# Shorter first phase of expert tiles: tile split, planning tables, spare-row tail and the closing schedule of the MoE part

A Trainium2 kernel in raw Bass, reviewed for correctness before it was run.

## The reference

~~~python
import numpy as np
import jax
import jax.numpy as jnp
def _softmax(x, axis=-1):
    return jax.nn.softmax(x, axis=axis)
def _gelu(x):
    return jax.nn.gelu(x, approximate=True)
def _silu(x):
    return jax.nn.silu(x)
def _sigmoid(x):
    return jax.nn.sigmoid(x)
def _layernorm(x, axis=-1, eps=1e-05):
    m = jnp.mean(x, axis=axis, keepdims=True)
    v = jnp.var(x, axis=axis, keepdims=True)
    return (x - m) / jnp.sqrt(v + eps)
def _scatter_add(tgt, idx, src, axis=0):
    return tgt.at[idx].add(src)
def _segment_sum(src, seg, n):
    return jax.ops.segment_sum(src, seg, n)
kernel_name = 'mk_xattn_ffn_d1_seqx_r4_b990bf'
def setup_inputs(seed: int=0):
    np.random.seed(seed)
    _w = jnp.asarray
    def _rec_inputs():
        import jax
        import jax.numpy as jnp
        _rk = jax.random.key(seed)
        x = -0.000125 + 0.9999 * jax.random.normal(jax.random.fold_in(_rk, 1), (4, 512, 512), jnp.float32)
        _lenS = 512 - jax.random.randint(jax.random.fold_in(_rk, 7), (4,), 0, max(1, 512 // 4) + 1, jnp.int32)
        _lenS2 = 1024 - jax.random.randint(jax.random.fold_in(_rk, 8), (4,), 0, max(1, 1024 // 4) + 1, jnp.int32)
        _ctx_2048P = jax.random.normal(jax.random.fold_in(_rk, 11), (4, 16, 512), jnp.float32)
        _ctx_2048c = jax.random.dirichlet(jax.random.fold_in(_rk, 511), 0.3 * jnp.ones((16,), jnp.float32), (4, 1024))
        _ctx_2048t = jnp.einsum('bsk,bkd->bsd', _ctx_2048c, _ctx_2048P)
        _ctx_2048t = _ctx_2048t * jax.lax.rsqrt(jnp.mean(jnp.square(_ctx_2048t)) + 1e-12) * 0.953939
        ctx_2048 = -1.52775e-05 + 0.999936 * (_ctx_2048t + 0.3 * jax.random.normal(jax.random.fold_in(_rk, 611), (4, 1024, 512), jnp.float32))
        return (x, ctx_2048)
    x, ctx_2048 = _rec_inputs()
    def _L0_xattn_setup():
        import jax, jax.numpy as jnp
        import numpy as np
        EPS = 1e-06
        NUM_HEADS = 16
        def _feature_map(x):
            return jnp.where(x > 0, x + 1.0, jnp.exp(x))
        key = jax.random.key(seed)
        ks = jax.random.split(key, 7)
        B, L, S, D = (4, 1024, 1024, 512)
        sc = 1.0 / np.sqrt(D)
        return {'query': jax.random.normal(ks[0], (B, L, D), jnp.float32), 'kv': jax.random.normal(ks[1], (B, S, D), jnp.float32), 'Wq': jax.random.normal(ks[2], (D, D), jnp.float32) * sc, 'Wg': jax.random.normal(ks[3], (D, D), jnp.float32) * sc, 'bg': jnp.ones((D,), jnp.float32), 'Wkv': jax.random.normal(ks[4], (2 * D, D), jnp.float32) * sc, 'Wo': jax.random.normal(ks[5], (D, D), jnp.float32) * sc}
    _L0_xattn_all = _L0_xattn_setup()
    _L0_xattn_in = {k: v for k, v in _L0_xattn_all.items() if k in ('Wq', 'Wg', 'bg', 'Wkv', 'Wo')}
    del _L0_xattn_all
    def _L0_ffn_setup():
        import jax, jax.numpy as jnp
        import numpy as np
        K_TOP = 2
        key = jax.random.key(seed)
        k0, k1, k2 = jax.random.split(key, 3)
        B, S, D, E, F = (4, 512, 512, 8, 512)
        x = jax.random.normal(k0, (B, S, D), dtype=jnp.float32)
        Wr = jax.random.normal(k1, (D, E), dtype=jnp.float32) * 0.02
        We = jax.random.normal(k2, (E, D, F), dtype=jnp.float32) * 0.02
        be = jnp.zeros((E, F), dtype=jnp.float32)
        return {'x': x, 'Wr': Wr, 'We': We, 'be': be}
    _L0_ffn_all = _L0_ffn_setup()
    _L0_ffn_in = {k: v for k, v in _L0_ffn_all.items() if k in ('Wr', 'We', 'be')}
    del _L0_ffn_all
    return {'x': x, 'ctx_2048': ctx_2048, 'L0_xattn_Wq': _L0_xattn_in['Wq'], 'L0_xattn_Wg': _L0_xattn_in['Wg'], 'L0_xattn_bg': _L0_xattn_in['bg'], 'L0_xattn_Wkv': _L0_xattn_in['Wkv'], 'L0_xattn_Wo': _L0_xattn_in['Wo'], 'L0_ffn_Wr': _L0_ffn_in['Wr'], 'L0_ffn_We': _L0_ffn_in['We'], 'L0_ffn_be': _L0_ffn_in['be']}
def reference(x, ctx_2048, L0_xattn_Wq, L0_xattn_Wg, L0_xattn_bg, L0_xattn_Wkv, L0_xattn_Wo, L0_ffn_Wr, L0_ffn_We, L0_ffn_be):
    import jax
    import jax.numpy as jnp
    def _L0_xattn_ref(query, kv, Wq, Wg, bg, Wkv, Wo):
        import jax, jax.numpy as jnp
        import numpy as np
        EPS = 1e-06
        NUM_HEADS = 16
        def _feature_map(x):
            return jnp.where(x > 0, x + 1.0, jnp.exp(x))
        B, L, D = query.shape
        S = kv.shape[1]
        H = NUM_HEADS
        hd = D // H
        q = query @ Wq.T
        gate = jax.nn.sigmoid(query @ Wg.T + bg)
        kvp = kv @ Wkv.T
        k, v = jnp.split(kvp, 2, axis=-1)
        q = _feature_map(q.reshape(B, L, H, hd).transpose(0, 2, 1, 3))
        k = _feature_map(k.reshape(B, S, H, hd).transpose(0, 2, 1, 3))
        v = v.reshape(B, S, H, hd).transpose(0, 2, 1, 3)
        kv_summary = jnp.einsum('bhsd,bhse->bhde', k, v)
        k_sum = k.sum(axis=-2)
        z = 1.0 / (jnp.einsum('bhld,bhd->bhl', q, k_sum)[..., None] + EPS)
        attn = jnp.einsum('bhld,bhde->bhle', q, kv_summary) * z
        attn = attn.transpose(0, 2, 1, 3).reshape(B, L, D)
        out = attn * gate @ Wo.T
        return out
    def _L0_ffn_ref(x, Wr, We, be):
        import jax, jax.numpy as jnp
        import numpy as np
        K_TOP = 2
        logits = jnp.einsum('bsd,de->bse', x, Wr)
        w, sel = jax.lax.top_k(logits, K_TOP)
        w = jax.nn.softmax(w, axis=-1)
        E = We.shape[0]
        gate = jnp.einsum('bsk,bske->bse', w, jax.nn.one_hot(sel, E, dtype=w.dtype))
        out = jnp.zeros(x.shape[:2] + (We.shape[2],), dtype=x.dtype)
        for e in range(E):
            out = out + gate[..., e:e + 1] * (jnp.einsum('bsd,df->bsf', x, We[e]) + be[e])
        return out
    x = x + _L0_xattn_ref(_layernorm(x, axis=-1), ctx_2048, L0_xattn_Wq, L0_xattn_Wg, L0_xattn_bg, L0_xattn_Wkv, L0_xattn_Wo)
    x = x + _L0_ffn_ref(_layernorm(x, axis=-1), L0_ffn_Wr, L0_ffn_We, L0_ffn_be)
    return x
_drawn_inputs = setup_inputs
def setup_inputs(seed=0):
    import zlib
    import numpy as np
    out = dict(_drawn_inputs(seed))
    spreads = {'L0_xattn_bg': (1.0, 0.2), 'L0_ffn_be': (0.0, 0.1)}
    factors = {}
    for name, (base, spread) in spreads.items():
        noise = np.random.default_rng([zlib.crc32(name.encode()), seed]).standard_normal(out[name].shape)
        drawn = base * np.exp(spread * noise) if base else spread * noise
        out[name] = jnp.asarray(drawn.astype(out[name].dtype))
    for name, factor in factors.items():
        out[name] = (out[name] * factor).astype(out[name].dtype)
    return out
~~~

## The kernel before

This version passed the check below.

Parts that the change does not touch are left out, as marked.

~~~python
from contextlib import ExitStack
import concourse.bass as bass
from concourse import mybir
F32 = mybir.dt.float32
F32R = mybir.dt.float32r
BF16 = mybir.dt.bfloat16
U32 = mybir.dt.uint32
I32 = mybir.dt.int32
ALU = mybir.AluOpType
ACT = mybir.ActivationFunctionType
AX_X = mybir.AxisListType.X
P = 128
HEADS = 16
ATTN_EPS = 1e-6
NORM_EPS = 1e-5
def xattn_moe_kernel(nc, x, ctx_in, wq_t, wg_t, bg, wkv_t, wo_t, wr, we, be, out):
    B, L, D = x.shape
    S = ctx_in.shape[1]
    E = we.shape[0]
    KT = D // P
    ST = S // P
    TT = L // P
    G = D // P
    HG = HEADS // G
    HD = D // HEADS
    CW = P + HG
    HC = HD + 1
    assert L == D == 512 and ST == 8 and TT == KT == 4 and E == 8
    W = D + 2 * E
    GATES, TOKEN, PADDED = D, D + E, D + E + 1
    ROWS = B * L + P
    PAIRS = 2 * B * L
    M0 = (2 * (B - 1) * L - E * (P - 1) + P - 1) // P
    M_ALL = PAIRS // P + E - 1
    M1 = M_ALL - M0
    STEPS = B * L // P
    assert M0 == 17 and M_ALL == 39
    XS, YS = 4, 4
    xs_dram = nc.dram_tensor("xs", [E * ROWS + YS * P, W], F32, kind="Internal").ap()
    wx_dram = nc.dram_tensor("we_halves", [E, P, 2 * KT * D], F32, kind="Internal").ap()
    out_rows = out.rearrange("b l d -> (b l) d")
    with ExitStack() as stack:
        def sb(name, shape, dt=F32):
            return stack.enter_context(nc.sbuf_tensor(name, shape, dt))
        def sem(name):
            return stack.enter_context(nc.semaphore(name))
        R = sb("R", [P, 2 * E, KT, D], F32R)
        WK, WV, WQ, WG, WO = range(5)
        W_AT = [2, 4, 6, 8, 12]
        def w_hi(n):
            return R[:, W_AT[n], :, :]
        def w_lo(n):
            return R[:, W_AT[n] + 1, :, :]
        xT_hi, xT_lo = R[:, 10, :, :], R[:, 11, :, :]
        ctxT_hi = R[:, 14, 0:2, :].rearrange("p s (k c) -> p s k c", k=KT)
        ctxT_lo = R[:, 14, 2:4, :].rearrange("p s (k c) -> p s k c", k=KT)
        agT_hi = R[:, 15, 0:2, :].rearrange("p s (k c) -> p s k c", k=KT)
        agT_lo = R[:, 15, 2:4, :].rearrange("p s (k c) -> p s k c", k=KT)
        aux = sb("aux", [P, 4, D], F32R)
        xsT_hi = aux[:, 0:2, :].rearrange("p s (k c) -> p s k c", k=KT)
        xsT_lo = aux[:, 2:4, :].rearrange("p s (k c) -> p s k c", k=KT)
        wraw = sb("wraw", [P, 2, KT, D])
        w_raw = [wraw[:, 0, :, :], wraw[:, 1, :, :]]
        x_raw = wraw[:, 1, :, :]
        e_raw = wraw[:, 0, :, :]
        BUF = 4 * D + G * 2 * CW + 2 * D
        buf = sb("buf", [P, BUF])
        ctx_raw = buf[:, 0:4 * D].rearrange("p (s t d) -> p s t d", s=2, t=2)
        vones = buf[:, 4 * D:4 * D + 2 * G * CW].rearrange("p (s g c) -> p s g c", s=2, g=HEADS)
        expk = buf[:, 4 * D + 2 * G * CW:BUF].rearrange("p (s d) -> p s d", s=2)
        expq = expk
        xs_raw = buf[:, 0:XS * W].rearrange("p (s c) -> p s c", s=XS)
        be_all = wraw[:, :, :, :].rearrange("p s t d -> p (s t) d")
        khat = sb("khat", [P, 2, D])
        y_sb = [khat[:, 0, :], khat[:, 1, :], expk[:, 0, :], expk[:, 1, :]]
        kvbd = sb("kvbd", [P, G, CW])
        zeros = sb("zeros", [P, W])
        bias = sb("bias", [P, D])
        num = sb("num", [P, 2, W])
        qhat = sb("qhat", [P, G, L])
        x2T = qhat[:, :, :].rearrange("p t (k c) -> p t k c", k=KT)
        gate = sb("gate", [P, TT, D])
        x2 = gate
        w_raw += [gate[:, :, :], qhat[:, :, :], w_raw[0]]
        normed = sb("normed", [P, 2, W])
        rows = [normed[:, 0, :], normed[:, 1, :], num[:, 0, :], num[:, 1, :]]
        xn = [r[:, 0:D] for r in rows]
        ident = sb("ident", [P, P])
        before = sb("before", [P, P], BF16)
        ones = sb("ones", [P, P], BF16)
        full = [num[:, 0, 0:P], num[:, 0, P:2 * P]]
        mask = sb("mask", [P, CW])
        wr_sb = sb("wr_sb", [P, KT, E])
        iota8 = sb("iota8", [P, E])
        iota_t = sb("iota_t", [P, M1])
        free_rows = sb("free_rows", [P, -(-M1 // YS), YS])
        free_row = free_rows[:, :, :].rearrange("p a s -> p (a s)")[:, 0:M1]
        spare = sb("spare", [P, YS, 2 * E])
        steps = sb("steps", [P, STEPS])
        token = sb("token", [P, 2])
        token_b = sb("token_b", [P, 2], BF16)
        place_p = sb("place_p", [P, P], BF16)
        below = sb("below", [P, E, E])
        stats = sb("stats", [P, 6])
        mv = sb("mv", [P, 2, TT, 2])
        rstd = sb("rstd", [P, 2, TT])
        mhalf = sb("mhalf", [P, TT])
        shift = sb("shift", [P, 2, TT])
        den = sb("den", [P, 2, HEADS])
        z = sb("z", [P, 2, HEADS])
        lg = sb("lg", [P, E])
        top = sb("top", [P, E])
        gap = sb("gap", [P, 1])
        egap = sb("egap", [P, 1])
        total = sb("total", [P, 1])
        idx8 = sb("idx8", [P, E], U32)
        idf = sb("idf", [P, TT, E])
        both = sb("both", [P, 2, 2, E])
        gate_1 = sb("gate_1", [P, E])
        early = sb("early", [P, 2, E])
        early_members = sb("early_members", [P, 2, E], BF16)
        early_run = sb("early_run", [P, E])
        member_place = sb("member_place", [P, 2, E])
        list_place = sb("list_place", [P, 2, E])
        pad_token = sb("pad_token", [P, E])
        members = sb("members", [P, 2, E], BF16)
        w_top = sb("w_top", [P, 2])
        pos = sb("pos", [P, E])
        prod = sb("prod", [P, 2, E])
        rank_t = sb("rank_t", [P, 2])
        run = sb("run", [P, E])
        xidx = sb("xidx", [P, TT, 2], U32)
        w_sel = sb("w_sel", [P, 2 * YS])
        out_idx = sb("out_idx", [P, 2 * YS], U32)
        used = sb("used", [P, 1 + E])
        shift_e = sb("shift_e", [P, E])
# ... lines 137 to 141 left out
        tile_b = sb("tile_b", [P, M1])
        tile_expert = sb("tile_expert", [P, M_ALL], I32)
        tile_row = sb("tile_row", [P, M_ALL], I32)
        tile_alone = sb("tile_alone", [P, M_ALL], I32)
        pad_row = sb("pad_row", [P, E], I32)
        tp = [stack.enter_context(nc.psum_tensor(f"tp{i}", [P, KT, P], F32)) for i in range(2)]
        pj = [stack.enter_context(nc.psum_tensor(f"pj{i}", [P, D], F32)) for i in range(4)]
        kvb = [stack.enter_context(nc.psum_tensor(f"kvb{i}", [P, D], F32)) for i in range(2)]
# ... lines 150 to 157 left out
        scattered = [sem(f"scattered{i}") for i in range(TT)]
        padded, ends_known = sem("padded"), sem("ends_known")
        xs_loaded = [sem(f"xs_loaded{i}") for i in range(XS)]
        added = [sem(f"added{i}") for i in range(YS)]
        paid, y_scaled = sem("paid"), sem("y_scaled")
        kept, pads_marked, pads_found = sem("kept"), sem("pads_marked"), sem("pads_found")
# ... lines 164 to 166 left out
        N_CONSTS = 11 + 2 + 2 * TT + 2
# ... lines 168 to 174 left out
        PER = {
# ... lines 176 to 182 left out
        SEMS = {name: sem(name) for name in PER}
        def nth(name, b, i):
            return (b + 1) * PER[name] + i + 1
        MOE = {name: sem(name) for name in ("t_m", "h_m", "l_m", "m_done", "y_copied")}
        def mth(m):
            return m + 3
        KEYS = []
# ... lines 190 to 200 left out
        QUERIES = [("Q", "", g) for g in range(G)]
        QUERIES += [("G", "", 0), ("A", "", 0), ("G", "", 1), ("A", "", 1), ("T", "a", 0), ("G", "", 2), ("A", "", 2),
                    ("T", "a", 1), ("O", "", 0), ("G", "", 3), ("A", "", 3), ("T", "a", 2), ("O", "", 1), ("T", "a", 3),
                    ("O", "", 2), ("T", "c", 0), ("O", "", 3)]
        TP_USES, PJ_USES = [], []
        for step, kind, i in KEYS + QUERIES:
            if step == "T":
                TP_USES.append(("h_z", i, -1) if kind == "z" else ("l_" + kind, i, 0))
            else:
                PJ_USES += {"P": [("expk" if kind == "k" else "v_copied", i, 0)], "L": [("logit_copied", i, -1)],
                            "K": [("ranked", i, -1)], "KV": [], "Q": [("expq", i, 0)], "G": [("biased", i, 0)],
                            "A": [("ag", i, 0)] * 2, "O": [("x2", i, 0)]}[step]
        TP_USES = TP_USES[-1:] + TP_USES[:-1]
        assert TP_USES[0] == ("l_c", 0, 0) and len(TP_USES) % 2 == 0 and len(PJ_USES) % 4 == 0
        def place(uses, name, i, second=0):
            return [use[:2] for use in uses].index((name, i)) + second
        def tp_bank(name, i):
            return tp[place(TP_USES, name, i) % 2]
        def halves(kind, i):
            if kind == "x":
                return xT_hi[:, :, i * P:(i + 1) * P], xT_lo[:, :, i * P:(i + 1) * P]
            hi, lo = (ctxT_hi, ctxT_lo) if kind == "c" else (agT_hi, agT_lo)
            return hi[:, i % 2, :, :], lo[:, i % 2, :, :]
        def pj_bank(name, i, second=0):
            return pj[place(PJ_USES, name, i, second) % 4]
        CHUNKS = {}
        for step, kind, i in KEYS:
            if step in ("L", "K") or kind == "z":
                CHUNKS[step, i] = 2 * KT + len(CHUNKS)
        assert len(CHUNKS) == 3 * KT
        def chunk_loaded(u):
            return w_loaded[u if u < 2 * KT else 2 * KT + u // KT - 2]
        def tiles(m):
            return [("T", "m", m + 1), ("M", "", m)]
        START = tiles(0) + [("T", "z", 0), ("T", "z", 1)] + tiles(1) + [("L", "", 0), ("T", "z", 2)] + tiles(2)
        START += [("L", "", 1), ("T", "z", 3)] + tiles(3) + [("K", "", 0)] + tiles(4) + [("L", "", 2)] + tiles(5)
        START += [("K", "", 1)] + tiles(6) + [("L", "", 3)] + tiles(7) + [("K", "", 2)] + tiles(8) + [("K", "", 3)]
        for m in range(9, M_ALL):
            START += tiles(m) + ([("C", "", 0)] if m == M0 - 2 else [])
        START.remove(("T", "m", M_ALL))
        block = stack.enter_context(nc.Block())
        @block.sync
        def _(sp):
            srcs = [wkv_t[:, 0:D], wkv_t[:, D:2 * D], wq_t, wg_t, wo_t]
            def load_w_chunks(n):
                for k in range(KT):
                    sp.dma_start(w_raw[n][:, k, :], srcs[n][k * P:(k + 1) * P, :]).then_inc(chunk_loaded(KT * n + k), 16)
            def load_w(n):
                sp.dma_start(w_raw[n], srcs[n].rearrange("(k p) d -> p k d", p=P)).then_inc(chunk_loaded(KT * n), 16)
            def ctx_pair(b, j):
                sp.wait_ge(SEMS["t_c"], nth("t_c", b, 2 * j - 3))
                sp.dma_start(ctx_raw[:, j % 2, :, :],
                             ctx_in[b, 2 * j * P:(2 * j + 2) * P, :].rearrange("(t p) d -> p t d", p=P)).then_inc(ctx_loaded[j % 2], 16)
            def store_x2(b):
                sp.wait_ge(SEMS["x2"], nth("x2", b, TT - 1))
                sp.dma_start(out_rows[bass.ds(b * L, L), :].rearrange("(t p) d -> p t d", p=P), x2[:, :, :]).then_inc(x2_stored, 16)
            def load_x(b):
                sp.dma_start(x_raw, x[b, :, :].rearrange("(t p) d -> p t d", p=P)).then_inc(x_loaded, 16)
            sp.dma_start(ctx_raw[:, 0, 0, :], ctx_in[0, 0:P, :]).then_inc(ctx_first, 16)
            load_w_chunks(WK)
            sp.dma_start(ctx_raw[:, 0, 1, :], ctx_in[0, P:2 * P, :]).then_inc(ctx_loaded[0], 16)
            load_w_chunks(WV)
            sp.dma_start(wr_sb[:, :, :], wr.rearrange("(k p) e -> p k e", p=P)).then_inc(small_loaded, 16)
            sp.dma_start(bias[:, :], bg.rearrange("(a d) -> a d", a=1).broadcast_to((P, D))).then_inc(small_loaded, 16)
            load_w(WQ)
            ctx_pair(0, 1)
            load_w(WG)
            sp.wait_ge(w_low, KT)
            load_w(WO)
            sp.wait_ge(w_low, 2 * KT)
            load_x(0)
            ctx_pair(0, 2)
            ctx_pair(0, 3)
            with sp.Fori(0, B - 1) as b:
                ctx_pair(b + 1, 0)
                ctx_pair(b + 1, 1)
                store_x2(b)
                load_x(b + 1)
                ctx_pair(b + 1, 2)
                ctx_pair(b + 1, 3)
            def load_tile(m):
                row = sp.value_load(tile_row[0:1, m:m + 1], min_val=0, max_val=E * ROWS + (YS - 1) * P)
                if m >= XS:
                    sp.wait_ge(MOE["t_m"], mth(m - XS))
                    sp.wait_ge(paid, m - XS + 1)
                sp.dma_start(xs_raw[:, m % XS, :], xs_dram[bass.ds(row, P), :]).then_inc(xs_loaded[m % XS], 16)
            def load_halves(e):
                sp.wait_ge(wx_stored, 16 * 2 * e)
                sp.wait_ge(we_ready, 16 * e)
                sp.dma_start(R[:, 2 * e:2 * e + 2, :, :].rearrange("p a k d -> p (a k d)").bitcast(F32), wx_dram[e, :, :]).then_inc(we_ready, 16)
            sp.wait_ge(SEMS["k"], nth("k", B - 1, ST - 1))
            load_halves(1)
            sp.wait_ge(SEMS["v"], nth("v", B - 1, ST - 1))
            load_halves(2)
            sp.wait_ge(wx_stored, 16 * 2 * (E - 1))
            sp.dma_start(be_all[:, 0:4, :], be[0:4, :].rearrange("(a e) d -> a e d", a=1).broadcast_to((P, 4, D))).then_inc(be_loaded, 16)
            sp.wait_ge(SEMS["q"], nth("q", B - 1, G - 1))
            load_halves(3)
            sp.wait_ge(consts, N_CONSTS)
            sp.dma_start(xs_dram[E * ROWS:E * ROWS + YS * P, D:W].rearrange("(s p) c -> p s c", p=P), spare[:, :, :]).then_inc(padded, 16)
            sp.wait_ge(planned, 1)
            for t in range(TT):
                sp.wait_ge(scattered[t], 32 * (B - 1))
            for m in range(XS):
                load_tile(m)
            sp.wait_ge(SEMS["g"], nth("g", B - 1, TT - 1))
            load_halves(4)
            load_halves(5)
            load_tile(XS)
            store_x2(B - 1)
            sp.wait_ge(SEMS["wo"], nth("wo", B - 1, TT - 1))
            load_halves(6)
            load_tile(XS + 1)
            load_halves(7)
            for m in range(XS + 2, M0 - 3):
                load_tile(m)
            sp.wait_ge(ends_known, 1)
            for m in range(M0 - 3, M0):
                for e in range(3 * (m - M0 + 3), min(3 * (m - M0 + 4), E)):
                    row = sp.value_load(pad_row[0:1, e:e + 1], min_val=0, max_val=E * ROWS - P)
                    sp.dma_start(xs_dram[bass.ds(row, P), :], zeros[:, :]).then_inc(padded, 16)
                load_tile(m)
            for s in range(YS):
                sp.wait_ge(added[s], 16)
            sp.wait_ge(padded, 16 * E + 16)
            sp.wait_ge(planned, 2)
            for t in range(TT):
                sp.wait_ge(scattered[t], 32 * B)
            for m in range(M0, M_ALL):
                load_tile(m)
        @block.gpsimd
        def _(pool):
            for name in ("scale_x", "scale_x2"):
                pool.sem_inc(SEMS[name], PER[name])
            pool.sem_inc(x2_stored, 16)
# ... lines 336 to 362 left out
            nc.gpsimd.iota(iota_t[:, :], pattern=[[1, M1]], base=0, channel_multiplier=0,
                           allow_small_or_imprecise_dtypes=True).then_inc(consts, 1)
            nc.gpsimd.iota(free_rows[:, :, :], pattern=[[0, -(-M1 // YS)], [P, YS]], base=E * ROWS, channel_multiplier=0,
                           allow_small_or_imprecise_dtypes=True).then_inc(consts, 1)
            link(nc.gpsimd.memset(spare[:, :, :], 0.0))
            nc.gpsimd.iota(spare[:, :, E:E + 1], pattern=[[P, YS], [0, 1]], base=0, channel_multiplier=1,
                           allow_small_or_imprecise_dtypes=True).then_inc(consts, 1)
            nc.gpsimd.iota(steps[:, :], pattern=[[P, STEPS]], base=0, channel_multiplier=0,
# ... lines 371 to 389 left out
            def scatter(b, t):
                pool.wait_ge(SEMS["slot"], nth("slot", b, t))
                passed()
                for j in range(2):
                    nc.gpsimd.indirect_dma_start(out=xs_dram[:, :], out_offset=bass.IndirectOffsetOnAxis(ap=xidx[:, t, j:j + 1], axis=0),
                                                 in_=rows[t], in_offset=None).then_inc(scattered[t], 16)
            def scale(k, t0, n, name, b, i):
# ... lines 397 to 430 left out
            pool.wait_ge(zeroed, 1)
            for s in range(YS):
                pool.dma_start(xs_dram[bass.ds(E * ROWS + s * P, P), 0:D], zeros[:, 0:D]).then_inc(added[s], 16)
            pool.wait_ge(w_low, 2 * KT)
            pool.wait_ge(consts, N_CONSTS)
# ... lines 436 to 449 left out
            with pool.Fori(0, B - 1) as b:
# ... lines 451 to 465 left out
                cut_to_dram(2 * b + 3, 1)
                assert n_step[0] == start + per
            n_step[:] = [start + per * (B - 1), 0, 0]
            last = B - 1
            for t in range(TT):
                scale(1, t, 1, "_x2", last, t)
            def add_rows(m):
                slot = m % YS
                if m == 0:
                    pool.wait_ge(x2_stored, 16 * B)
                if m == M0:
                    pool.wait_ge(x2_stored, 16 * B + 16)
                pool.wait_ge(y_scaled, m + 1)
                if m >= 1:
                    alone = pool.value_load(tile_alone[0:1, m:m + 1], min_val=0, max_val=16)
                    for d in range(1, min(m, YS - 1) + 1):
                        pool.wait_ge(added[(m - d) % YS], alone + 16 * ((m - d) // YS + 1))
                passed()
                nc.gpsimd.indirect_dma_start(out=out_rows[:, :], out_offset=bass.IndirectOffsetOnAxis(ap=out_idx[:, m % (2 * YS):m % (2 * YS) + 1], axis=0),
                                             in_=y_sb[slot], in_offset=None, compute_op=ALU.add).then_inc(added[slot], 16)
            for step, kind, i in START:
                if step == "M":
                    if i == M0 + 2:
                        pool.wait_ge(planned, 2)
                    if i >= 2:
                        add_rows(i - 2)
                elif step == "K":
                    scatter(last, i)
            add_rows(M_ALL - 2)
            add_rows(M_ALL - 1)
            for s in range(YS):
                pool.wait_ge(added[s], 16 * ((M_ALL - 1 - s) // YS + 2))
        @block.scalar
        def _(act):
# ... lines 500 to 514 left out
            LAST = B - 1
# ... lines 516 to 533 left out
            def keys(b, before_):
                for step, kind, i in KEYS:
                    if before_ is None and (step, i) in CHUNKS and kind in ("", "z"):
                        high_w(CHUNKS[step, i])
                    elif step == "T":
                        high(kind, b if kind != "z" else before_, i)
                    elif step == "P" and kind == "k":
                        act.wait_ge(SEMS["k"], nth("k", b, i))
                        act.wait_ge(SEMS["kv"], nth("kv", b, i - 2))
# ... lines 543 to 545 left out
                    elif step == "P":
                        act.wait_ge(SEMS["v"], nth("v", b, i))
                        act.wait_ge(SEMS["kv"], nth("kv", b, i - 2))
                        nc.scalar.copy(vones[:, i % 2, :, 0:HD], pj_bank("v_copied", i)[:, :].rearrange("p (g c) -> p g c", g=HEADS)).then_inc(SEMS["v_copied"], 1)
                        if i == 0 and before_ is not None:
                            norm_x2(before_, TT - 1)
                        if i in (4, 5):
# ... lines 553 to 558 left out
            def queries(b):
                for step, kind, i in QUERIES:
                    if step == "T" and kind == "c":
                        if b is LAST:
                            high_m(0, 0)
# ... lines 564 to 572 left out
                    elif step == "G":
                        act.wait_ge(SEMS["biased"], nth("biased", b, i))
                        nc.scalar.activation(gate[:, i, :], gate[:, i, :], ACT.Tanh, scale=0.5).then_inc(SEMS["gate"], 1)
                    elif step == "O" and i >= 1:
                        if b is LAST:
                            bias_in(i - 1)
# ... lines 579 to 599 left out
            def scale_y(m):
                act.wait_ge(MOE["y_copied"], mth(m))
                nc.scalar.activation(y_sb[m % YS], y_sb[m % YS], ACT.Identity, scale=w_sel[:, m % (2 * YS):m % (2 * YS) + 1]).then_inc(y_scaled, 1)
            for step, kind, i in START:
                if step == "T" and kind == "m":
                    high_m(i, i % 2)
                elif step == "T":
# ... lines 607 to 613 left out
                elif step == "L":
                    exp_gap(LAST, i)
            scale_y(M_ALL - 1)
        @block.vector
        def _(dve):
# ... lines 619 to 634 left out
            LAST = B - 1
# ... lines 636 to 673 left out
            def rank_two(b, t, bank):
# ... lines 675 to 680 left out
                link(nc.vector.tensor_reduce(rank_t[:, :], prod[:, :, :], AX_X, ALU.add))
                nc.vector.scalar_tensor_tensor(xidx[:, t, :], idf[:, t, 0:2], float(ROWS), rank_t[:, :], ALU.mult, ALU.add).then_inc(SEMS["slot"], 1)
                dve.wait_ge(SEMS["slot"], nth("slot", b, t))
                if b == 0 and t < 2:
                    nc.vector.tensor_copy(early[:, t, :], pos[:, :])
                    nc.vector.tensor_copy(early_members[:, t, :], members[:, t, :])
                    nc.vector.tensor_copy(early_run[:, :], run[:, :]).then_inc(kept, 1)
                    dve.wait_ge(kept, t + 1)
            def keys(b, before_):
                for step, kind, i in KEYS:
                    if before_ is None and (step, i) in CHUNKS and kind in ("", "z"):
                        low_w(CHUNKS[step, i])
                    elif step == "T" and kind != "z":
                        low(kind, b, i)
                    elif step == "P" and kind == "k":
                        dve.wait_ge(SEMS["expk"], nth("expk", b, i))
                        nc.vector.scalar_tensor_tensor(khat[:, i % 2, :], expk[:, i % 2, :], 1.0, khat[:, i % 2, :],
# ... lines 698 to 729 left out
            def residual(b, t):
# ... lines 731 to 736 left out
                centre(1, t, 1, "mean_x2")
            def queries(b, planning=()):
                for step, kind, i in QUERIES:
                    if step == "T" and kind == "c":
                        if b is LAST:
                            low_m(0, 0)
# ... lines 743 to 747 left out
                    elif step == "Q":
                        dve.wait_ge(SEMS["expq"], nth("expq", b, i))
                        nc.vector.scalar_tensor_tensor(qhat[:, i, :], expq[:, i % 2, :], 1.0, qhat[:, i, :],
                                                       ALU.min, ALU.add).then_inc(SEMS["qhat"], 1)
                        next(planning, None) if b is LAST else None
                    elif step == "G":
                        if i == 0:
# ... lines 755 to 763 left out
            def pay(m):
                e = dve.value_load(tile_expert[0:1, m:m + 1], min_val=0, max_val=E - 1)
                chosen[m] = e
                n = m % (2 * YS)
                row = xs_raw[:, m % XS, :]
                nc.vector.tensor_scalar(w_sel[:, n:n + 1], row[:, bass.ds(e + GATES, 1)], 1.0, None, ALU.mult)
# ... lines 770 to 794 left out
            def plan_full(tmp):
                count_tiles(tmp, 1, STEPS * (B - 1) // B, ALU.is_ge)
                first_tiles(tmp)
                link(nc.vector.tensor_scalar(used[:, 1:1 + E], tb[:, :], -1.0, float(M0), ALU.mult, ALU.add))
                link(nc.vector.scalar_tensor_tensor(used[:, 1:1 + E], used[:, 1:1 + E], 0.0, nt[:, 1:1 + E], ALU.max, ALU.min))
                yield
                tiles_of(tmp, 0, M0, iota_t)
                nc.vector.tensor_scalar(tile_alone[:, 0:M0], tile_t[:, 0:M0], 0.0, 16.0, ALU.is_equal, ALU.mult)
                yield
                link(nc.vector.tensor_scalar(tile_b[:, 0:M0], tile_e[:, 0:M0], float(ROWS), None, ALU.mult))
                nc.vector.scalar_tensor_tensor(tile_row[:, 0:M0], tile_t[:, 0:M0], float(P), tile_b[:, 0:M0], ALU.mult, ALU.add).then_inc(planned, 1)
                dve.wait_ge(planned, 1)
            def plan_rest(tmp):
                at = 2 * M1 * E
                iota_r, tile_u, tile_o = [tmp[:, at + i * M1:at + i * M1 + M1] for i in range(3)]
                shift_r, crowded = tmp[:, at + 3 * M1:at + 3 * M1 + E], tmp[:, at + 3 * M1 + E:at + 3 * M1 + 2 * E + 1]
                nc.vector.scalar_tensor_tensor(pad_row[:, :], iota8[:, :], float(ROWS), run[:, :], ALU.mult, ALU.add).then_inc(ends_known, 1)
                count_tiles(tmp, 0, STEPS, ALU.is_gt)
                link(nc.vector.tensor_tensor(nt[:, 1:1 + E], nt[:, 1:1 + E], used[:, 1:1 + E], ALU.subtract))
# ... lines 814 to 822 left out
                yield
                big, more = tiles_of(tmp, M0, M1, iota_r)
                link(nc.vector.tensor_tensor(more, big, over(shift_r[:, :], M1), ALU.mult))
                link(nc.vector.tensor_reduce(tile_u[:, :], more, AX_X, ALU.add))
                link(nc.vector.tensor_scalar(tile_t[:, :], tile_t[:, :], 0.0, 16.0, ALU.is_equal, ALU.mult))
                link(nc.vector.tensor_tensor(tile_u[:, :], tile_u[:, :], tile_t[:, :], ALU.max))
                link(nc.vector.tensor_scalar(tile_t[:, :], iota_t[:, :], 0.0, 16.0, ALU.is_equal, ALU.mult))
                link(nc.vector.tensor_tensor(tile_alone[:, M0:M_ALL], tile_u[:, :], tile_t[:, :], ALU.max))
                yield
                link(nc.vector.tensor_tensor(more, big, over(shift_e[:, :], M1), ALU.mult))
                link(nc.vector.tensor_reduce(tile_o[:, :], more, AX_X, ALU.add))
                link(nc.vector.tensor_tensor(tile_t[:, :], iota_r[:, :], tile_o[:, :], ALU.add))
                link(nc.vector.tensor_scalar(tile_e[:, :], tile_e[:, :], float(ROWS), None, ALU.mult))
                link(nc.vector.scalar_tensor_tensor(tile_b[:, :], tile_t[:, :], float(P), tile_e[:, :], ALU.mult, ALU.add))
                link(nc.vector.scalar_tensor_tensor(tile_t[:, :], iota_r[:, :], 0.0, free_row[:, :], ALU.is_lt, ALU.mult))
                nc.vector.tensor_tensor(tile_row[:, M0:M_ALL], tile_b[:, :], tile_t[:, :], ALU.max).then_inc(planned, 1)
                dve.wait_ge(planned, 2)
            def mark_pads():
# ... lines 841 to 849 left out
                for t in range(2):
                    for e in range(E):
                        last = nc.vector.tensor_scalar(marks[:, t, e, :], place_p[:, :], list_place[:, t, e:e + 1], None, ALU.is_equal)
                    last.then_inc(pads_marked, 1)
                    yield
            def find_pads(bank):
                dve.wait_ge(pads_found, 1)
                link(nc.vector.tensor_copy(list_place[:, 0, :], bank[:, 0:E]))
                nc.vector.tensor_tensor(pad_token[:, :], bank[:, E:2 * E], list_place[:, 0, :], ALU.add).then_inc(pads_found, 1)
                dve.wait_ge(pads_found, 2)
            low_w(0)
            low("c", 0, 0)
            for u in range(1, 2 * KT):
                low_w(u)
            dve.wait_ge(small_loaded, 32)
            dve.wait_ge(consts, N_CONSTS)
            keys(0, None)
            for b in range(B - 1):
                queries(b)
                keys(b + 1, b)
            queries(B - 1, plan_full(khat[:, 0, :]))
            def copy_y(m):
                dve.wait_ge(MOE["m_done"], mth(m))
                if m == 0:
                    dve.wait_ge(be_loaded, 16 * (1 + TT))
                if m >= YS:
                    dve.wait_ge(added[m % YS], 16 * (m // YS + 1))
                nc.vector.tensor_tensor(y_sb[m % YS], pj[m % 2][:, :], be_all[:, bass.ds(chosen[m], 1), :].rearrange("p a d -> p (a d)"), ALU.add).then_inc(MOE["y_copied"], 1)
            planning, marking = plan_rest(bias[:, :]), mark_pads()
            for step, kind, i in START:
                if step == "T" and kind == "m":
                    low_m(i, i % 2)
                    pay(i)
                elif step == "M":
                    copy_y(i)
                    if 9 <= i < 12:
                        next(planning, None)
                    if 12 <= i < 15:
                        next(marking, None)
                elif step == "L":
                    pick_two(LAST, i, pj[2 + i % 2])
                elif step == "K":
                    rank_two(LAST, i, pj[2 + i % 2])
                elif step == "C":
                    find_pads(pj[2])
        @block.tensor
        def _(pe):
            for name in ("t_c", "t_x", "t_a", "t_z", "k", "v", "kv", "q", "g", "at", "wo", "logit", "prefix"):
                pe.sem_inc(SEMS[name], PER[name])
            for name in ("t_m", "m_done"):
                pe.sem_inc(MOE[name], 2)
            pe.wait_ge(pool_step, 3)
            LAST = B - 1
            def free(uses, banks, b, name, i, second=0):
                n = place(uses, name, i, second)
                b = b - uses[n][2]
                was, j, off = uses[n - len(banks)]
                pe.wait_ge(SEMS[was], nth(was, (b if n >= len(banks) else b - 1) + off, j))
                return banks[n % len(banks)]
            def turn(kind, b, i, src, bank=None):
                if bank is None:
                    bank = free(TP_USES, tp, b, "h_z" if kind == "z" else "l_" + kind, i)
                for k in range(KT):
                    last = nc.tensor.transpose(bank[:, k, :], src[:, k * P:(k + 1) * P], ident[:, :])
                last.then_inc(SEMS["t_" + kind], 1)
            def three(bank, s_hi, s_lo, m_hi, m_lo, chunk0=None):
                for k in range(KT):
                    if chunk0 is not None:
                        pe.wait_ge(w_low, chunk0 + k + 1)
                    nc.tensor.matmul(bank[:, :], s_hi(k), m_hi(k), start=(k == 0), stop=False)
                    nc.tensor.matmul(bank[:, :], s_hi(k), m_lo(k), start=False, stop=False)
                    last = nc.tensor.matmul(bank[:, :], s_lo(k), m_hi(k), start=False, stop=(k == KT - 1))
                return last
# ... lines 923 to 939 left out
            def keys(b, before_):
                for step, kind, i in KEYS:
                    if before_ is None and (step, i) in CHUNKS and kind in ("", "z"):
                        continue
                    if step == "T" and kind == "c":
                        turn_c(b, i)
                    elif step == "T" and kind == "x":
                        pe.wait_ge(SEMS["xn"], nth("xn", b, i))
                        turn("x", b, i, xn[i])
# ... lines 949 to 951 left out
                    elif step == "P":
# ... lines 953 to 955 left out
                        three(free(PJ_USES, pj, b, "expk" if kind == "k" else "v_copied", i),
                              lambda k: ctxT_hi[:, i % 2, k, :], lambda k: ctxT_lo[:, i % 2, k, :],
                              lambda k: w_hi(w)[:, k, :], lambda k: w_lo(w)[:, k, :],
                              KT * w if before_ is None and i == 0 else None).then_inc(SEMS[kind], 1)
                    elif step == "L":
                        logits_of(before_, i, free(PJ_USES, pj, before_, "logit_copied", i))
                    elif step == "K":
                        prefix_of(before_, i, free(PJ_USES, pj, before_, "ranked", i))
                    elif step == "KV":
                        if before_ is None and i == 0:
                            pe.wait_ge(consts, N_CONSTS)
                        pe.wait_ge(SEMS["khat"], nth("khat", b, i))
# ... lines 968 to 970 left out
                        for n in range(HEADS):
                            g, r = n // HG, n % HG
                            last = nc.tensor.matmul(kvp[r * HD:(r + 1) * HD, g, :], khat[:, i % 2, n * HD:(n + 1) * HD], vones[:, i % 2, n, :],
                                                    start=(i == 0 and g == 0), stop=(i == ST - 1), skip_group_check=True, tile_position=(0, r * HD))
                        last.then_inc(SEMS["kv"], 1)
            def turn_m(m):
# ... lines 977 to 981 left out
            def queries(b):
                for step, kind, i in QUERIES:
# ... lines 984 to 991 left out
                    elif step == "A":
# ... lines 993 to 1000 left out
                        last.then_inc(SEMS["at"], 1)
                    elif step == "T" and kind == "c":
                        if b is LAST:
                            pe.wait_ge(SEMS["l_a"], nth("l_a", LAST, 2))
# ... lines 1005 to 1033 left out
            pe.wait_ge(SEMS["l_a"], nth("l_a", LAST, TT - 1))
            for step, kind, i in START:
                if step == "T" and kind == "m":
                    turn_m(i)
                elif step == "M":
                    if i == M0:
                        pe.wait_ge(planned, 2)
                    expert(i, i % 2)
# ... lines 1042 to 1059 left out
_INS = ["x", "ctx_2048", "L0_xattn_Wq", "L0_xattn_Wg", "L0_xattn_bg", "L0_xattn_Wkv", "L0_xattn_Wo",
        "L0_ffn_Wr", "L0_ffn_We", "L0_ffn_be"]
_TURNED = {"L0_xattn_Wq", "L0_xattn_Wg", "L0_xattn_Wkv", "L0_xattn_Wo"}
_OUTS = [((4, 512, 512), "float32")]
def kernel(**inputs):
# ... lines 1065 to 1070 left out
    for name in _INS:
        a = _np.ascontiguousarray(_np.asarray(inputs[name]).T if name in _TURNED else inputs[name])
        arrays[f"in_{name}_dram"] = a
        args.append(nc.dram_tensor(f"in_{name}_dram", a.shape, _mybir.dt.from_np(a.dtype), kind="ExternalInput").ap())
    for i, (shape, dtype) in enumerate(_OUTS):
        dt = _mybir.dt.from_np(_np.dtype(dtype))
        args.append(nc.dram_tensor(f"out_{i}_dram", shape, dt, kind="ExternalOutput").ap())
# ... lines 1078 to 1082 left out
~~~

## The change

The MoE part handles `M0` full expert tiles while the last batch is still being routed, then the remaining `M1` tiles. This version lowers `M0` from its upper bound of 17 to 13, so partly filled and spare tiles can start earlier. The last batch's logit and rank steps move forward among the tiles, and the second plan and the pad marking move with them. The spare-row tail shrinks to the gate, token and padded columns, which offsets the larger planning tables in SBUF.

~~~diff
--- before.py
+++ after.py
@@ -29,13 +29,13 @@
     W = D + 2 * E
     GATES, TOKEN, PADDED = D, D + E, D + E + 1
     ROWS = B * L + P
     PAIRS = 2 * B * L
-    M0 = (2 * (B - 1) * L - E * (P - 1) + P - 1) // P
+    M0 = 13
     M_ALL = PAIRS // P + E - 1
     M1 = M_ALL - M0
     STEPS = B * L // P
-    assert M0 == 17 and M_ALL == 39
+    assert M0 <= (2 * (B - 1) * L - E * (P - 1) + P - 1) // P and M_ALL == 39
     XS, YS = 4, 4
     xs_dram = nc.dram_tensor("xs", [E * ROWS + YS * P, W], F32, kind="Internal").ap()
     wx_dram = nc.dram_tensor("we_halves", [E, P, 2 * KT * D], F32, kind="Internal").ap()
     out_rows = out.rearrange("b l d -> (b l) d")
@@ -94,9 +94,9 @@
         iota8 = sb("iota8", [P, E])
         iota_t = sb("iota_t", [P, M1])
         free_rows = sb("free_rows", [P, -(-M1 // YS), YS])
         free_row = free_rows[:, :, :].rearrange("p a s -> p (a s)")[:, 0:M1]
-        spare = sb("spare", [P, YS, 2 * E])
+        spare = sb("spare", [P, YS, E + 2])
         steps = sb("steps", [P, STEPS])
         token = sb("token", [P, 2])
         token_b = sb("token_b", [P, 2], BF16)
         place_p = sb("place_p", [P, P], BF16)
@@ -232,11 +232,11 @@
             return w_loaded[u if u < 2 * KT else 2 * KT + u // KT - 2]
         def tiles(m):
             return [("T", "m", m + 1), ("M", "", m)]
         START = tiles(0) + [("T", "z", 0), ("T", "z", 1)] + tiles(1) + [("L", "", 0), ("T", "z", 2)] + tiles(2)
-        START += [("L", "", 1), ("T", "z", 3)] + tiles(3) + [("K", "", 0)] + tiles(4) + [("L", "", 2)] + tiles(5)
-        START += [("K", "", 1)] + tiles(6) + [("L", "", 3)] + tiles(7) + [("K", "", 2)] + tiles(8) + [("K", "", 3)]
-        for m in range(9, M_ALL):
+        START += [("L", "", 1), ("T", "z", 3)] + tiles(3) + [("K", "", 0), ("L", "", 2)] + tiles(4)
+        START += [("K", "", 1), ("L", "", 3)] + tiles(5) + [("K", "", 2)] + tiles(6) + [("K", "", 3)]
+        for m in range(7, M_ALL):
             START += tiles(m) + ([("C", "", 0)] if m == M0 - 2 else [])
         START.remove(("T", "m", M_ALL))
         block = stack.enter_context(nc.Block())
         @block.sync
@@ -296,9 +296,9 @@
             sp.dma_start(be_all[:, 0:4, :], be[0:4, :].rearrange("(a e) d -> a e d", a=1).broadcast_to((P, 4, D))).then_inc(be_loaded, 16)
             sp.wait_ge(SEMS["q"], nth("q", B - 1, G - 1))
             load_halves(3)
             sp.wait_ge(consts, N_CONSTS)
-            sp.dma_start(xs_dram[E * ROWS:E * ROWS + YS * P, D:W].rearrange("(s p) c -> p s c", p=P), spare[:, :, :]).then_inc(padded, 16)
+            sp.dma_start(xs_dram[E * ROWS:E * ROWS + YS * P, D:D + E + 2].rearrange("(s p) c -> p s c", p=P), spare[:, :, :]).then_inc(padded, 16)
             sp.wait_ge(planned, 1)
             for t in range(TT):
                 sp.wait_ge(scattered[t], 32 * (B - 1))
             for m in range(XS):
@@ -881,11 +881,11 @@
                     low_m(i, i % 2)
                     pay(i)
                 elif step == "M":
                     copy_y(i)
+                    if 7 <= i < 10:
+                        next(planning, None)
                     if 9 <= i < 12:
-                        next(planning, None)
-                    if 12 <= i < 15:
                         next(marking, None)
                 elif step == "L":
                     pick_two(LAST, i, pj[2 + i % 2])
                 elif step == "K":
~~~

## The check

The check is the build for the chip, then a run in the instruction-level simulator with its race detector on. The run must end, and the outputs must be finite and agree with the reference within bounds. The ways it can end:

A. it passes
B. a data race: two accesses to the same memory (SBUF, PSUM or DRAM) that nothing orders, a PSUM bank conflict among them
C. a semaphore race: a wait that different increments can meet, or an increment or clear that is not ordered with a wait and can change what the wait sees
D. deadlock or hang: instructions wait on each other for ever, whether the build finds the cycle, the simulator stops, or the run times out
E. NaN or inf turns up in an output or on the way
F. wrong values: finite, but they differ from the reference by more than the check allows
G. a read of memory that was never written or still holds another tile's data, or an access out of bounds
H. the build refuses the kernel: no space, an operand or instruction that the hardware rules do not allow, or a check of the builder such as low-precision accumulation
I. the chip stops the program with an error

## The review, before the run

**Spare rows (least trusted).** `xs_dram` rows have `W = 528` columns. For spare rows the pool writes `0:D`. SP now writes only `D:D + E + 2`, so columns 522..527 are never written.

`load_tile` still copies full `W`-wide rows. The sum of per-expert ceilings is usually below 39, so spare rows are normally loaded. The simulator's NaN fill would then land in six columns of `xs_raw`.

The named fields are gates 512..519, `TOKEN` 520 and `PADDED` 521. The visible gate read, `row[:, bass.ds(e + GATES, 1)]` with `e <= 7`, ends at 519. The matmul data are the D columns, and `be` comes from `be_all`. No shown compute reads 522 or above; the rest of `pay` is hidden. This is safe unless the check objects to a plain copy of unwritten bytes.

**Plan scratch.** `plan_rest` uses `bias`, 512 wide. With `M1 = 26`, `at = 416`, the three tables end at 494, `shift_r` at 502 and `crowded` at 511. It fits with one column left. `plan_full` needs about 2·13·8 = 208 of 512. `iota_t` has 26 columns and `M0` needs 13.

**SBUF space.** The visible tables grow by 16 bytes each and `spare` shrinks by 96. Visible tensors plus the hidden `nt`, `tb`, `tile_t` and `tile_e` come to about 212.4 kB, against the roughly 208 KiB (212,992 bytes) usable per partition that the SBUF page of the Trainium skill gives. It is tight, and padding is unknown.

**Plan order on VectorE.** `K 3` now follows tile 6. `plan_rest` is stepped at i = 7, 8, 9, so it sees the final `run`. It ends with `dve.wait_ge(planned, 2)`. Marking runs at 9, 10, 11; at 9 the planning step comes first in the code. `C` follows tile 11, and `pay(13)` follows `C`, so `pad_token` is ready for the first second-phase tile. Both generators get three steps, as before.

**PSUM banks.** L and K share `pj[2 + i % 2]`. Bank order is unchanged: pj2 gets L0, K0, L2, K2, C; pj3 gets L1, K1, L3, K3. L2 now directly follows K0. The old gap, `tiles(4)`, needed only VectorE work issued before K0, so it could not have ordered the reuse. The hidden wait that passed before must be explicit.

**SP waits.** Tiles 6..9 load first. `ends_known` comes at M 7, which needs only tiles up to 8. Pads are written before tiles 10, 11 and 12 (3 + 3 + 2 = 8). `padded` reaches 16·8 + 16. `planned` 2 comes at M 9, which needs tile 10, already issued. No cycle.

**Pool.** The four last scatters follow `add_rows(1)` to `add_rows(4)`. `copy_y(7)` needs `add_rows(3)`, queued after scatter 1, whose slot VectorE has already produced. `copy_y(8)` needs `add_rows(4)`, after scatter 2. No cycle. The waits `i == M0 + 2` and `m == M0` follow the constant.

**`added` semaphores.** By `ends_known`, `copy_y(4..7)` has seen every slot at 32, so SP's later wait for 16 is already met.

**DRAM overlap.** First-phase tiles are full tiles of three batches, with at least 17 guaranteed and 13 used. Pads start at the final `run`, above every scattered row. Second-phase loads wait for `padded`, `scattered` and `planned`.

**Accumulate order.** 17 and 13 are both 1 mod 4, so spare index and y slot keep their relation. The first second-phase tile is forced alone by `iota_t == 0`. Spares with the same tokens are four apart and share a y slot, whose reuse waits on `added`.

**Shared plan tables.** The second plan writes columns 13 and up of `tile_row`, `tile_alone` and presumably `tile_expert`. Other engines are then reading lower columns.

**Numerics.** The same terms are added in a slightly different order.

A 66%, B 5%, C 2%, D 3%, E 9%, F 3%, G 7%, H 4%, I 1%
Forecast: A.

## The result

The version produced NaN or inf.

~~~text
NonfiniteError: xs has 768 nan elements, 1.1363636363636365%
~~~

## The repair

A later version passed the same check. Against the failing version:

~~~diff
--- before.py
+++ after.py
@@ -291,18 +291,20 @@
             sp.wait_ge(SEMS["k"], nth("k", B - 1, ST - 1))
             load_halves(1)
             sp.wait_ge(SEMS["v"], nth("v", B - 1, ST - 1))
             load_halves(2)
             sp.wait_ge(wx_stored, 16 * 2 * (E - 1))
             sp.dma_start(be_all[:, 0:4, :], be[0:4, :].rearrange("(a e) d -> a e d", a=1).broadcast_to((P, 4, D))).then_inc(be_loaded, 16)
             sp.wait_ge(SEMS["q"], nth("q", B - 1, G - 1))
             load_halves(3)
             sp.wait_ge(consts, N_CONSTS)
+            for s in range(YS):
+                sp.wait_ge(added[s], 16)
             sp.dma_start(xs_dram[E * ROWS:E * ROWS + YS * P, D:D + E + 2].rearrange("(s p) c -> p s c", p=P), spare[:, :, :]).then_inc(padded, 16)
             sp.wait_ge(planned, 1)
             for t in range(TT):
                 sp.wait_ge(scattered[t], 32 * (B - 1))
             for m in range(XS):
                 load_tile(m)
             sp.wait_ge(SEMS["g"], nth("g", B - 1, TT - 1))
             load_halves(4)
             load_halves(5)
@@ -314,20 +316,18 @@
             load_halves(7)
             for m in range(XS + 2, M0 - 3):
                 load_tile(m)
             sp.wait_ge(ends_known, 1)
             for m in range(M0 - 3, M0):
                 for e in range(3 * (m - M0 + 3), min(3 * (m - M0 + 4), E)):
                     row = sp.value_load(pad_row[0:1, e:e + 1], min_val=0, max_val=E * ROWS - P)
                     sp.dma_start(xs_dram[bass.ds(row, P), :], zeros[:, :]).then_inc(padded, 16)
                 load_tile(m)
-            for s in range(YS):
-                sp.wait_ge(added[s], 16)
             sp.wait_ge(padded, 16 * E + 16)
             sp.wait_ge(planned, 2)
             for t in range(TT):
                 sp.wait_ge(scattered[t], 32 * B)
             for m in range(M0, M_ALL):
                 load_tile(m)
         @block.gpsimd
         def _(pool):
             for name in ("scale_x", "scale_x2"):
@@ -424,19 +424,19 @@
                 pool.wait_ge(e_high, 2 * e + h - 1)
                 nc.gpsimd.tensor_tensor(aux[:, 2:4, :], e_raw[:, ks, :], aux[:, 0:2, :].bitcast(F32),
                                         ALU.subtract).then_inc(wx_low, 1)
                 pool.wait_ge(wx_low, u + 1)
                 passed()
                 pool.dma_start(wx_dram[bass.ds(e, 1), :, :].rearrange("x p (a k d) -> p (x a) k d", a=2, k=KT)[:, :, ks, :],
                                aux[:, :, :].rearrange("p (a k) d -> p a k d", a=2).bitcast(F32)).then_inc(wx_stored, 16)
             pool.wait_ge(zeroed, 1)
             for s in range(YS):
-                pool.dma_start(xs_dram[bass.ds(E * ROWS + s * P, P), 0:D], zeros[:, 0:D]).then_inc(added[s], 16)
+                pool.dma_start(xs_dram[bass.ds(E * ROWS + s * P, P), :], zeros[:, :]).then_inc(added[s], 16)
             pool.wait_ge(w_low, 2 * KT)
             pool.wait_ge(consts, N_CONSTS)
             load_first(0)
             load_first(1)
             for k in range(KT):
                 cut_first(k)
                 if k + 2 < KT:
                     load_first(k + 2)
             pool.sem_inc(we_ready, 16)
~~~

## Which parts matter

Each of these was run through the same check:

- only the part of the repair at lines 300 to 300 (from `sp.dma_start(xs_dram[E * ROWS:E * ROWS + YS * P, D:D + E + 2].rearrang`) of the failing version: produced NaN or inf, as before
- only the part of the repair at lines 323 to 324 (from `for s in range(YS):`) of the failing version: produced NaN or inf, as before
- only the part of the repair at lines 433 to 433 (from `pool.dma_start(xs_dram[bass.ds(E * ROWS + s * P, P), 0:D], zeros[:, 0:`) of the failing version: passed the check

## Why

**The fault.** The cause is the narrowed spare-row tail. A row of `xs_dram` has `W = D + 2 * E` = 528 columns. For the `YS * P` spare rows at the end, two writers are shown:

- The pool queue writes columns 0..511: `pool.dma_start(xs_dram[bass.ds(E * ROWS + s * P, P), 0:D], zeros[:, 0:D])`.
- SP writes the tail. Before the change this was `D:W` from a `spare` of `2 * E` columns, so 0:512 and 512:528 met and every byte was defined.

After the change SP writes only `D:D + E + 2`, which is 512..521. Columns 522..527 of the spare rows get no write in any line shown. The simulator fills unwritten memory with NaN.

The reader did not shrink. `load_tile` still copies whole rows: `sp.dma_start(xs_raw[:, m % XS, :], xs_dram[bass.ds(row, P), :])`. A tile that the second plan sends to a spare row, through `free_row`, therefore copies 128 rows with six undefined columns each.

**The message.** 128 rows × 6 columns = 768 elements. The copied block has 128 × 528 = 67,584 elements, and 768 / 67,584 = 1.13636 %. Both numbers and the name `xs` fit one load of one fully spare block. The complaint falls on the source of that copy, so no arithmetic on the six columns is needed. The evidence does not say which tile `m` it was.

**The repair.** The part at line 433 decides. The pool write becomes `xs_dram[bass.ds(E * ROWS + s * P, P), :]` from `zeros[:, :]`, so all 528 columns of the spare rows are written, and SP then overwrites 512..521. That part alone passed. It removes the undefined bytes themselves, so it is a cure and does not merely quiet the check. In the code shown, though, nothing computes with columns 522..527, so the final outputs may never have depended on them.

The part at line 300 adds a wait on `added[s]` before SP's tail write, and the part at lines 323 to 324 drops the later wait. Each alone still produced NaN or inf, because neither writes a missing byte.

The early wait belongs with the wider pool write. Once the pool writes whole rows, its write and SP's tail overlap in columns 512..521, and the tail must land last. With the wait at line 300 that order is explicit, and the wait at lines 323 to 324 repeats a condition SP has already met.

The line 433 part passed without the early wait. Whether an omitted line orders the two writes, or the check simply did not object, is not settled.

**Not involved.** The repair leaves `M0 = 13`, the new `START` order, and the moved `planning` and `marking` steps as they are. With only line 433 changed the version passes, so none of them causes this failure.

Another way is to restore `spare` to `2 * E` columns and SP's write to `D:W`. This costs back 96 bytes per partition; it is not run, and whether it still fits in SBUF beside the larger planning tables is not shown.

## On a chip

In the lines shown, only the checker objects: on a chip the copy would carry whatever HBM held into columns 522..527 of `xs_raw`, and no shown instruction computes with them. This rests on the code, with part of `pay` left out; nothing shown says what unwritten HBM holds on a chip.

## The review in hindsight

The review found the cause and ranked it first. It wrote that columns 522..527 "are never written", that `load_tile` still copies full rows, and that the NaN fill would land in "six columns of `xs_raw`". It then gave E only 9 % and forecast that the version passes.

The step that went wrong is the weight put on "This is safe unless the check objects to a plain copy of unwritten bytes." The sentence names the right exception. The review searched for a compute instruction that reads column 522 or above, found none shown, and let that lower the suspicion. It judged unlikely, without support, that a DMA which copies NaN is itself examined. The failure was reported on `xs`, the source of that copy.

The code gave a warning before any run. In the passing version the writers shown together cover whole rows of what `load_tile` reads: the scatters send `rows[t]`, which is `W` wide, the pads write `xs_dram[bass.ds(row, P), :]` from `zeros[:, :]`, and the spare rows had 0:D plus D:W. The change broke that full cover while `load_tile` kept its full-width read. The review's own remark that spare rows are normally loaded made the read a near certainty.

## What to carry to other kernels

When a write to a DRAM scratch tensor is narrowed, list the column ranges of all its writers and compare their union with what each reader copies, not with what the later arithmetic uses. In this check, a copy whose source held six unwritten columns was enough to fail. When the gap is closed by widening a second writer, the two writes can overlap; where they do, order them by the first one's completion semaphore, since the Trainium skill page "DMA: Bandwidth & Descriptors" says a shared queue or engine does not.
